# A change to a kernel

A Trainium2 kernel in raw Bass for eight cores. Each change is traced through the code before it is run; then its result is given, and at the end why.

## The inputs

From the reference program:

~~~python
kernel_name = 'mk_early_fusion_d1_tok_img1024_r4_94bd29'
~~~

The reference program's inputs, by name, type and shape, before any split over the cores:

~~~text
x: float32 [32, 3, 96, 96]
txt: float32 [32, 32, 256]
L0_tok_W: float32 [256, 768]
L0_tok_b: float32 [256]
L0_tok_pos_embd: float32 [1, 36, 256]
L0_attn_Wqkv: float32 [768, 256]
L0_attn_Wg: float32 [16, 256]
L0_attn_bg: float32 [16]
L0_attn_Wb: float32 [16, 256]
L0_attn_bb: float32 [16]
L0_attn_Wout: float32 [256, 256]
L0_ffn_router_w: float32 [256, 8]
L0_ffn_w1: float32 [8, 256, 256]
L0_ffn_w2: float32 [8, 256, 256]
L0_ffn_shared_gate_up: float32 [256, 512]
L0_ffn_shared_down: float32 [256, 256]
L0_ffn_shared_gate_w: float32 [256, 1]
~~~

## The kernel

This version passes the check below. Parts that the changes do not touch are left out, as marked.

~~~python
from contextlib import ExitStack
import concourse.bass as bass
from concourse import mybir
F32 = mybir.dt.float32
I32 = mybir.dt.int32
U32 = mybir.dt.uint32
ALU = mybir.AluOpType
ACT = mybir.ActivationFunctionType
AX = mybir.AxisListType
P = 128
CORES = 8
B_ALL = 32
B = B_ALL // CORES
D = 256
KD = D // P
H, DH = 16, 16
# ... lines 17 to 19 left out
KP = PD // P
E = 8
# ... lines 22 to 24 left out
STEPS = (PATCHES, TXT)
TILES = len(STEPS)
TOK = tuple(B * s for s in STEPS)
TOK_MAX = max(TOK)
PARTS = tuple(-(-t // P) for t in TOK)
DIMS = DH // KD
SUB = tuple(t // n for t, n in zip(TOK, PARTS))
C = 4
HALVES = 2
ROWS = DH // HALVES
LANES = B * H
assert HALVES * LANES == P
QUAD = H * HALVES
QUADS = P // QUAD
TURNS = ROWS // QUADS
CHUNKS = tuple(s // C for s in STEPS)
CHUNK0 = (0, CHUNKS[0])
# ... lines 42 to 45 left out
KEYS_END, QUERIES_END = (NEWTON, NEWTON + ROOT_STEPS), (NEWTON + ROOT_STEPS,) * TILES
RSTD_BANK, GATE_BANK, PAIR_BANK, QK_BANK = (4, 6), (7, 7), (0, 0), (5, 7)
PAIRS_AT = (0, CHUNKS[0] * KK)
NORMS_AT = ((0, STEPS[0]), (2 * STEPS[0], 2 * STEPS[0] + STEPS[1]))
NORMS = 2 * sum(STEPS)
FIRST_NORMS = STEPS[0]
# ... lines 52 to 60 left out
PIECE = KP // PIECES
UNITS = E + 2
UP_BANKS = 3
SUMS_AT = (9,)
FIRST_DOWN = (4, 5, 0, 6, 1, 2, 3, 7, E)
DOWN_BEFORE = 6
EARLY = (2, 4)
LAST_UP = (0, 1, 2, 3, 4, E, E + 1, 5, 6, 7)
LAST_HIDDEN = tuple(u for u in LAST_UP if u <= E)
LAST_DOWN = (0, 1, 2, 3, 4, E, 5, 6, 7)
LAST_BANKS = (1, 2, 3, 4)
# ... lines 72 to 81 stand in the diff
def group_no(i, grp):
    return sum(len(g) for g in GROUPS[:i]) + grp
def cell_end(i, grp):
    a, b = GROUPS[i][grp]
    return min(b, a + CELL_MOST)
def largest_group(solves):
    return max(GROUPS[i][grp][1] - GROUPS[i][grp][0] for i, grp in solves)
def group_of(i, c):
    return next(n for n, (a, b) in enumerate(GROUPS[i]) if a <= c < b)
SUMS = (((0, 4), (4, 7)), ((0, 4),))
SUM_END = tuple(g[-1][1] for g in SUMS)
SUM0 = (0, len(SUMS[0]))
READS = 2
OLAST0 = (0, CHUNKS[0] - SUM_END[0])
WARM_PIECE, WARM_MEAN = (9, 2, 3), 2
WARM_OUT, WARM_TURN, WARM_NORM = 10, 3, 5
# ... lines 98 to 109 stand in the diff
    with ExitStack() as ctx:
        def sb(name, shape, dt=F32):
            return ctx.enter_context(nc.sbuf_tensor(name, shape, dt))
        def per_tile(name, shape_of, dt=F32):
            return [sb(f"{name}{i}", shape_of(i), dt) for i in range(TILES)]
        def sem(name):
            return ctx.enter_context(nc.semaphore(name))
        cst = sb("cst", [P, CONSTS])
        patch_room = sb("patch_room", [P, KP * (D + TOK[0])])
# ... lines 119 to 144 left out
        def heads(n, i, order="p (b k t) -> p b k t"):
            at = KD * (n * TOK[i] + (5 * TOK[0] if i else 0))
            return heads_room[:, at:at + KD * TOK[i]].rearrange(order, b=B, k=KD)
        q_s, k_s, q_sq, k_sq = ([heads(n, i) for i in range(TILES)] for n in range(4))
        v_s = [heads(4, i, "p (k b t) -> p k b t") for i in range(TILES)]
        kk_prod = per_tile("kk_prod", lambda i: [P, B, KD, CHUNKS[i], KK])
        qk_prod = per_tile("qk_prod", lambda i: [P, B, KD, CHUNKS[i], QK])
# ... lines 152 to 154 left out
        kin, qin = (per_tile(n, lambda i: [P, DH, STEPS[i]]) for n in ("kin", "qin"))
        vin = per_tile("vin", lambda i: [P, STEPS[i], ROWS])
        n2, inv, newt = (sb(n, [P, NORMS]) for n in ("n2", "inv", "newt"))
        bits = sb("bits", [P, FIRST_NORMS], I32)
        key_norms = [inv[:, NORMS_AT[i][0]:NORMS_AT[i][0] + STEPS[i]] for i in range(TILES)]
        query_norms = [inv[:, NORMS_AT[i][1]:NORMS_AT[i][1] + STEPS[i]] for i in range(TILES)]
        beta_v = per_tile("beta_v", lambda i: [P, STEPS[i]])
        gam = per_tile("gam", lambda i: [P, CHUNKS[i], C, C + 1])
        gi = per_tile("gi", lambda i: [P, CHUNKS[i], C, C])
        beta_i = per_tile("beta_i", lambda i: [P, CHUNKS[i], C])
        first_k, first_q = (per_tile(n, lambda i: [P, CHUNKS[i], C]) for n in ("first_k", "first_q"))
        bgi, gq = (per_tile(n, lambda i: [P, CHUNKS[i], C, C]) for n in ("bgi", "gq"))
        A = per_tile("A", lambda i: [P, CHUNKS[i], C, C])
        X = per_tile("X", lambda i: [P, CHUNKS[i], C, ROWS + DH])
        dve_room = sb("dve_room", [P, largest_group(DVE_SOLVES), C - 1, ROWS + DH])
        pool_room = sb("pool_room", [P, largest_group(POOL_SOLVES), C - 1, ROWS + DH])
        kend = per_tile("kend", lambda i: [P, CHUNKS[i], DH, C])
        qdec = per_tile("qdec", lambda i: [P, CHUNKS[i], DH, C])
        PQ = per_tile("PQ", lambda i: [P, CHUNKS[i], C, C])
        S = sb("S", [P, sum(CHUNKS), ROWS, DH])
        prod = sb("prod", [P, ROWS, C, DH + 1])
        W = per_tile("W", lambda i: [P, CHUNKS[i], ROWS, C])
        terms = sb("terms", [P, ROWS, DH, C + 1])
        read = sb("read", [P, max(CHUNKS), DH + C, ROWS, C])
        def read_slots(i, c):
            flat = read[:, c].rearrange("p x r k -> p (x r k)")
            if c < SUM_END[i]:
                return flat.rearrange("p (x r k) -> p x r k", r=ROWS, k=C)
            return flat.rearrange("p (r k x) -> p x r k", r=ROWS, k=C)
        o_lane = per_tile("o_lane", lambda i: [P, ROWS, STEPS[i]])
# ... lines 185 to 202 left out
        hs = [room[:, 0:(E + 1) * KD * TOK[i]].rearrange("p (e k t) -> p e k t", e=E + 1, k=KD)
              for i, room in enumerate((heads_room, patch_room))]
# ... lines 205 to 207 left out
        bank = [ctx.enter_context(nc.psum_tensor(f"bank{n}", [P, 512], F32)) for n in range(8)]
        VAR, RSTD, LOGITS = TOK_MAX, 256, 400
        def stats(phase, i):
            return bank[5 if (phase, i) == (0, 1) else 0]
        def kk_sums(i):
            return bank[PAIR_BANK[i]][:, PAIRS_AT[i]:PAIRS_AT[i] + CHUNKS[i] * KK]
        def qk_sums(i):
            return bank[QK_BANK[i]][:, 0:CHUNKS[i] * QK]
        def cell_operands(i, grp):
            a, b = GROUPS[i][grp][0], cell_end(i, grp)
# ... lines 218 to 223 stand in the diff
            a, b = LANE_DIMS[i][part]
            return bank[n][:, 0:KD * (b - a) * STEPS[i]].rearrange("p (k j t) -> p k j t", k=KD, j=b - a)
        def value_block(i):
            return bank[VALUE_BANK][:, 0:KD * QUADS * STEPS[i]].rearrange("p (k r t) -> p k r t", k=KD, r=QUADS)
        def by_batch(n, i):
            return bank[n][:, 0:KD * TOK[i]].rearrange("p (k b t) -> p k b t", k=KD, b=B)
        (ld_const, ld_wk, ld_wvg, ld_wq, ld_txt, ld_out, ld_router, ld_up, ld_down, ld_shared) = (
            sem(n) for n in ("ld_const", "ld_wk", "ld_wvg", "ld_wq", "ld_txt", "ld_out", "ld_router",
                             "ld_up", "ld_down", "ld_shared"))
        comb_stored, comb_in = sem("comb_stored"), sem("comb_in")
        ld_patch = [sem(f"ld_patch{n}") for n in range(PIECES)]
        ld_wpatch = [sem(f"ld_wpatch{n}") for n in range(PIECES)]
        out_stored = [sem(f"out_stored{i}") for i in range(TILES)]
        (pe_patch, pe_mean, pe_var, pe_rstd, pe_k, pe_q, pe_gate, pe_v, pe_klanes, pe_vlanes, pe_qlanes, pe_n2, pe_kk, pe_qk, pe_lane_rstd, pe_sums, pe_turned, pe_wout,
         pe_router, pe_up, pe_down, pe_last_down, pe_h1) = (
            sem(n) for n in ("pe_patch", "pe_mean", "pe_var", "pe_rstd", "pe_k", "pe_q", "pe_gate", "pe_v", "pe_klanes", "pe_vlanes",
                             "pe_qlanes", "pe_n2",
# ... lines 241 to 250 stand in the diff
                             "pool_xk", "pool_solve", "pool_X", "pool_kend", "pool_gq", "pool_qdec", "pool_read",
                             "pool_hw"))
        (dve_const, dve_h, dve_xc, dve_vare, dve_x2, dve_kkp, dve_n2, dve_z, dve_newton, dve_beta, dve_gi, dve_bgi,
         dve_first, dve_A, dve_xk, dve_solve, dve_X, dve_PQ, dve_prod, dve_w, dve_terms, dve_S, dve_o,
         dve_h1, dve_lg, dve_z9, dve_route, dve_comb, dve_hprod, dve_hw, dve_out, dve_scaled, dve_acc) = (
            sem(n) for n in ("dve_const", "dve_h", "dve_xc", "dve_vare", "dve_x2", "dve_kkp", "dve_n2", "dve_z",
                             "dve_newton", "dve_beta", "dve_gi", "dve_bgi", "dve_first", "dve_A", "dve_xk", "dve_solve",
                             "dve_X", "dve_PQ", "dve_prod", "dve_w", "dve_terms", "dve_S", "dve_o",
                             "dve_h1", "dve_lg", "dve_z9", "dve_route", "dve_comb", "dve_hprod", "dve_hw",
                             "dve_out", "dve_scaled", "dve_acc"))
# ... lines 261 to 267 stand in the diff
                eng.wait_ge(dve_first, i + 1)
                eng.tensor_tensor(X[i][:, a:b, :, ROWS:], kin[i].rearrange("p j (n c) -> p n c j", c=C)[:, a:b],
                                  first_k[i][:, a:b].unsqueeze(3).to_broadcast([P, b - a, C, DH]), ALU.mult)\
                   .then_inc(keys_done, 1)
            def product(s):
                left = C - 1 - s
                if s == 0:
# ... lines 275 to 285 stand in the diff
                eng.wait_ge(product_done, at * (C - 1) + s + 1)
                eng.tensor_tensor(X[i][:, a:b, s + 1:C], X[i][:, a:b, s + 1:C], room[:, 0:b - a, 0:left],
                                  ALU.subtract).then_inc(done, 1)
            return [keys] + [part for s in range(C - 1) for part in (lambda s=s: product(s), lambda s=s: subtract(s))]
        def key_products(eng, i, done):
            eng.wait_ge(act_k, i + 1)
            k = k_s[i].rearrange("p b k (n c) -> p (b k) n c", c=C)
            out = kk_prod[i][:].rearrange("p b k n s -> p (b k) n s")
            for c in range(1, C):
                at = c * (c - 1) // 2
                eng.tensor_tensor(out[:, :, :, at:at + c],
                                  k[:, :, :, c:c + 1].to_broadcast([P, B * KD, CHUNKS[i], c]), k[:, :, :, 0:c],
                                  ALU.mult).then_inc(done, 1)
        @block.sync
        def _(sp):
            for n in range(PIECES):
                at = slice(n * PIECE, (n + 1) * PIECE)
                sp.dma_start(xin[:, at], patches[:, at]).then_inc(ld_patch[n], 16)
# ... lines 304 to 306 left out
            sp.wait_ge(pe_qk, TILES)
# ... lines 308 to 315 left out
            sp.wait_ge(pe_v, TILES)
            sp.wait_ge(comb_stored, 16)
            sp.dma_start(wq_room[:, 0:(E + 1) * TOK[0]], comb_d.rearrange("t e -> (t e)").unsqueeze(0)
                         .to_broadcast([P, (E + 1) * TOK[0]])).then_inc(comb_in, 16)
            for i in range(TILES):
# ... lines 321 to 325 left out
            for i in range(TILES):
                sp.wait_ge(out_stored[i], 16)
        @block.tensor
        def _(pe):
            def matmuls(dst, pairs, done=None):
                for n, (l, r) in enumerate(pairs):
                    mm = pe.matmul(dst, l, r, start=(n == 0), stop=(n == len(pairs) - 1))
                if done is not None:
                    mm.then_inc(done, 1)
# ... lines 335 to 340 left out
            def attended_means(i):
                matmuls(bank[4][:, 0:TOK[i]],
# ... lines 343 to 351 left out
            def deviations(i):
                s = SUB[i]
                pe.wait_ge(pool_rstd, norm_no(1, i) + 1)
                for part in range(PARTS[i]):
                    matmuls(stats(1, i)[:, RSTD + part * s:RSTD + (part + 1) * s],
                            [(rstd[i][:, part:part + 1].to_broadcast([s, P]), ident[0:s, 0:s])],
                            pe_rstd if part == PARTS[i] - 1 else None)
# ... lines 359 to 361 left out
            def lane_deviations(i):
                t, s = STEPS[i], SUB[i]
                def of(col):
                    def pairs(b):
                        part, first = divmod(b * t, s)
                        return [(col[:, part:part + 1].to_broadcast([s, QUAD]), ident[0:s, first:first + t])]
# ... lines 368 to 374 left out
            def project(i, m, blk):
                t, first = TOK[i], m * D + blk * P
# ... lines 377 to 387 left out
            def gates(i):
# ... lines 389 to 393 left out
                for m in range(2):
                    first = 3 * D + m * QUAD
# ... lines 396 to 400 left out
            def key_lanes(i, part):
# ... lines 402 to 406 left out
                else:
                    pe.wait_ge(act_k, TILES)
                    pe.wait_ge(v_in, TILES)
                dims_by_lane(i, part, KEY_BANK, k_s[i], pe_klanes)
            def query_lanes(i, part):
                if i == 0 and part == 0:
                    pe.wait_ge(act_qsq, TILES)
                elif i == 0:
                    pe.wait_ge(act_ksq, TILES)
                else:
                    pe.wait_ge(act_q, TILES)
                    pe.wait_ge(q_in, 1)
                dims_by_lane(i, part, QUERY_BANK, q_s[i], pe_qlanes)
            def dims_by_lane(i, part, banks, of, done):
# ... lines 421 to 426 left out
                mm.then_inc(done, 1)
# ... lines 428 to 435 left out
            def key_products(i):
                pe.wait_ge((dve_kkp, pool_kkp)[i], C - 1)
                if i == 1:
                    pe.wait_ge(dve_A, C - 1)
# ... lines 440 to 443 left out
            def other_norms(i, m, done=None):
# ... lines 445 to 447 left out
                at = NORMS_AT[i][m] - FIRST_NORMS
                head_sums(bank[NORM_BANK[1]][:, at:at + STEPS[i]], lambda b, blk: (k_sq, q_sq)[m][i][:, b, blk], done)
            def query_products(i):
                pe.wait_ge(pool_qkp, (i + 1) * C)
                if i == 0:
                    pe.wait_ge(dve_vare, TILES)
                else:
                    pe.wait_ge(dve_z, TILES)
                head_sums(qk_sums(i), lambda b, blk: qk_prod[i][:, b, blk].rearrange("p n s -> p (n s)"), pe_qk)
            def output_sums(i, n):
                a, b = SUMS[i][n]
                pe.wait_ge(pool_read, READS * (CHUNK0[i] + b))
                if n:
                    pe.wait_ge(act_sums, SUM0[i] + n)
# ... lines 462 to 466 left out
            def heads_turned(i):
                pe.wait_ge(act_sums, SUM0[i] + len(SUMS[i]))
                pe.wait_ge(dve_o, OLAST0[i] + CHUNKS[i] - SUM_END[i])
                by_turn = bank[4][:, 0:TURNS * TOK[i]].rearrange("p (q b t) -> p q b t", q=TURNS, b=B)
# ... lines 471 to 476 left out
            def attention_out(i):
                t = TOK[i]
                pe.wait_ge(act_turned, i + 1)
                pe.wait_ge(act_centred, TURNS)
                for blk in range(KD):
                    matmuls(bank[7][:, blk * t:(blk + 1) * t],
                            [(wo[:, n, blk * P:(blk + 1) * P], o_heads[i][:, n]) for n in range(TURNS)],
                            pe_wout if blk == KD - 1 else None)
            def router(i):
# ... lines 486 to 491 left out
                for part in range(PARTS[i]):
                    at = LOGITS + part * 16
                    matmuls(bank[LOGITS_BANK[i]][0:s, at:at + E + 1],
# ... lines 495 to 508 left out
            def first_up(u):
                if u < UP_BANKS:
                    pe.wait_ge(dve_terms, CHUNKS[0])
                    pe.wait_ge((q_in, q_in, k_in)[u], LANES_DONE[1])
                else:
# ... lines 514 to 516 left out
                    else:
                        pe.wait_ge(act_hs, old + 1)
                if u < EARLY[0]:
                    pe.wait_ge(dve_xc, norm_no(1, 0) + 1)
                else:
                    pe.wait_ge(dve_x2, 1)
                up(0, u, bank[1 + u % UP_BANKS], xc[0] if u < EARLY[0] else x2[0])
            def down(n):
                e, t = FIRST_DOWN[n], TOK[0]
# ... lines 526 to 532 stand in the diff
                    pe.wait_ge(dve_hw, e - POOL_WEIGHTS + 1)
                for blk in range(KD):
                    cols = slice(blk * P, (blk + 1) * P)
                    for f in range(KD):
                        mm = pe.matmul(bank[5 + blk][:, 0:t], wd[:, e, f, cols] if e < E else wsd[:, f, cols],
                                       hs[0][:, e, f, :], start=(n == 0 and f == 0), stop=(n == E and f == KD - 1))
                if n == E:
                    mm.then_inc(pe_down, 1)
            def last_up(n):
                u = LAST_UP[n]
                if n < len(LAST_BANKS):
                    if LAST_BANKS[n] == 4:
                        pe.wait_ge(dve_h1, TILES)
                    if n == 0:
                        pe.wait_ge(act_hs, E + 1)
                        pe.wait_ge(dve_hprod, 1)
                else:
# ... lines 550 to 552 left out
                    elif old == E + 1:
                        pe.wait_ge(dve_hprod, TILES)
                    else:
                        pe.wait_ge(act_hs, E + 2 + LAST_HIDDEN.index(old))
                if u < EARLY[1]:
                    pe.wait_ge(dve_xc, norm_no(1, 1) + 1)
                else:
                    pe.wait_ge(dve_x2, TILES)
                up(1, u, bank[LAST_BANKS[n % len(LAST_BANKS)]], xc[1] if u < EARLY[1] else x2[1])
            def last_down(n):
# ... lines 563 to 567 left out
                if e == E:
                    pe.wait_ge(dve_hprod, TILES)
                else:
                    pe.wait_ge(act_hs, E + 2 + LAST_HIDDEN.index(e))
                matmuls(bank[5 + n % 2][0:TOK[1], 0:D],
                        [(hprod[1][:, f, :] if e == E else hs[1][:, e, f, :],
                          wd[:, e, f, :] if e < E else wsd[:, f, :]) for f in range(KD)], pe_last_down)
            def last_tokens_turned():
                for blk in range(KD):
                    tr = pe.transpose(bank[7][0:TOK[1], blk * P:(blk + 1) * P], h1[1][:, blk, :], ident)
                tr.then_inc(pe_h1, 1)
            def warm(n):
                for _ in range(n):
                    pe.matmul(bank[3][:, 0:P], mean_w[:], mean_w[:], start=True, stop=True)
# ... lines 582 to 675 left out
        def _(act):
            act.preload_act_table_set("silu_and_others")
            for n in range(PIECES):
                at = slice(n * PIECE, min((n + 1) * PIECE, KP - 1))
                act.dma_start(wp[:, at], w_patch[:, at]).then_inc(ld_wpatch[n], 16)
# ... lines 681 to 683 left out
            def squares(phase, i):
                n = norm_no(phase, i)
                act.wait_ge(dve_xc, n + 1)
                act.activation(sq[i][:], xc[i][:], ACT.Square).then_inc(act_sq, 1)
            def deviations(i):
                act.wait_ge(dve_x2, i + 1)
                act.activation(rstd_all[i][:], stats(1, i)[:, RSTD:RSTD + TOK[i]], ACT.Copy).then_inc(act_rstd, 1)
            def lane_deviations(i):
                t = STEPS[i]
                sums = bank[RSTD_BANK[i]]
                act.wait_ge(pe_lane_rstd, i + 1)
                act.activation(rstd_l[i][:], sums[:, 0:t], ACT.Copy).then_inc(act_lane_rstd, 1)
# ... lines 696 to 701 left out
            def projected(dst, at, i, ready, done):
                act.wait_ge(ready, i + 1)
                act.activation(dst[i].rearrange("p b k t -> p k b t"), by_batch(at, i), ACT.Copy).then_inc(done, 1)
# ... lines 705 to 712 left out
            def values(i):
                act.wait_ge(pe_v, i + 1)
                act.activation(v_s[i], by_batch(VALUE_BANK, i), ACT.Copy).then_inc(act_v, 1)
            def lanes(dst, i, part, banks, ready, done):
                act.wait_ge(ready, (i and LANES_DONE[i - 1]) + part + 1)
                by_dim = dst[i][:].rearrange("p (k j) t -> p k j t", k=KD)
                act.activation(by_dim[:, :, slice(*LANE_DIMS[i][part])], lane_block(banks[i][part], i, part), ACT.Copy)\
                   .then_inc(done, 1)
# ... lines 721 to 724 left out
            def value_lanes(i):
                act.wait_ge(pe_vlanes, i + 1)
                act.activation(vin[i][:].rearrange("p t (k r) -> p k r t", k=KD), value_block(i), ACT.Copy)\
                   .then_inc(v_in, 1)
            def gates(i):
# ... lines 730 to 735 left out
                act.activation(gate[i][:], gate_t[i][:], ACT.Copy, scale=0.5, bias=0.5).then_inc(act_gate, 1)
            def decay(i, c):
                g = CHUNK0[i] + c
                if g == sum(CHUNKS) - 1:
# ... lines 740 to 742 left out
                act.activation(terms[:, :, :, C], S[:, g], ACT.Copy, scale=gam[i][:, c, C - 1, 0:1])\
                   .then_inc(act_decay, 1)
            def negated_values(i, c):
                g = CHUNK0[i] + c
                grp = group_of(i, c)
                if (i, grp) in DVE_SOLVES:
                    act.wait_ge(dve_X, (DVE_SOLVES.index((i, grp)) + 1) * (C - 1))
                else:
                    act.wait_ge(pool_X, (POOL_SOLVES.index((i, grp)) + 1) * (C - 1))
                if g > 1:
                    act.wait_ge(dve_w, g)
                act.activation(prod[:, :, :, DH], X[i][:, c, :, 0:ROWS].rearrange("p c r -> p r c"), ACT.Copy,
                               scale=-1.0).then_inc(act_neg, 1)
            def cells(i, grp):
                a, b = GROUPS[i][grp][0], cell_end(i, grp)
                keys, ends = cell_operands(i, grp)
                if (i, grp) in DVE_SOLVES:
                    act.wait_ge(dve_X, (DVE_SOLVES.index((i, grp)) + 1) * (C - 1))
                else:
                    act.wait_ge(pool_X, (POOL_SOLVES.index((i, grp)) + 1) * (C - 1))
                act.wait_ge(pool_kend, group_no(i, grp) + 1)
                if grp or i:
# ... lines 765 to 771 stand in the diff
                a, b = SUMS[i][n]
                act.wait_ge(pe_sums, SUM0[i] + n + 1)
# ... lines 774 to 779 stand in the diff
                    act.activation(sq[n][:].rearrange("p k t -> p (k t)")[:, 0:D], wo[:, n], ACT.Copy, scale=1.0 / D,
                                   accum_out=wo_mean[:, n:n + 1]).then_inc(act_wmean, 1)
            def output_weights_centred():
                for n in range(TURNS):
                    act.wait_ge(act_wmean, TURNS)
                    act.activation(wo[:, n], wo[:, n], ACT.Identity, scale=-1.0, bias=wo_mean[:, n:n + 1])\
                       .then_inc(act_centred, 1)
            def heads_turned(i):
                act.wait_ge(pe_turned, i + 1)
                act.activation(o_heads[i][:], bank[4][:, 0:TURNS * TOK[i]].rearrange("p (q t) -> p q t", q=TURNS),
                               ACT.Copy).then_inc(act_turned, 1)
            def hidden(e):
                if e < EARLY[0]:
                    act.wait_ge(dve_scaled, e + 1)
                    src = hs[0][:, e]
                else:
                    act.wait_ge(pe_up, e + 1)
                    src = blocks(1 + e % UP_BANKS, 0)
                act.activation(hs[0][:, e], src, ACT.Silu).then_inc(act_hs, 1)
            def last_hidden(e):
                n = LAST_UP.index(e)
# ... lines 801 to 806 left out
                act.activation(hs[1][:, e], src, ACT.Silu).then_inc(act_hs, 1)
            def last_tokens_turned():
                act.wait_ge(pe_h1, 1)
                act.activation(out_s[1][:], bank[7][0:TOK[1], 0:D], ACT.Copy).then_inc(act_h1, 1)
            def route_tanh(i):
                act.wait_ge(dve_z9, 2 * (i + 1))
                act.activation(t9[i][:], z9[i][:], ACT.Tanh, scale=0.5).then_inc(act_t9, 1)
            squares(0, 0)
            squares(0, 1)
# ... lines 816 to 826 left out
            cells(0, 0)
# ... lines 828 to 831 left out
            for c in range(CHUNKS[0]):
                if c:
                    negated_values(0, c)
                    decay(0, c)
                if c == 1:
                    act.preload_act_table_set("sqrt_and_others")
                    roots()
                    act.preload_act_table_set("silu_and_others")
                for _ in range(LANES_PLAN[c]):
                    late.pop(0)()
# ... lines 842 to 866 stand in the diff
            for e in LAST_HIDDEN[:5]:
                last_hidden(e)
            route_tanh(1)
            last_tokens_turned()
            for e in LAST_HIDDEN[5:]:
                last_hidden(e)
        @block.gpsimd
        def _(pool):
            pool.memset(minus_half[:], -0.5).then_inc(pool_const, 1)
            for i in range(TILES):
# ... lines 877 to 884 left out
            def query_products(i):
# ... lines 886 to 889 left out
                for c in range(C):
                    at = c * (c + 1) // 2
                    pool.tensor_tensor(out[:, :, :, at:at + c + 1],
                                       q[:, :, :, c:c + 1].to_broadcast([P, B * KD, CHUNKS[i], c + 1]),
                                       k[:, :, :, 0:c + 1], ALU.mult).then_inc(pool_qkp, 1)
            def by_chunk(ap):
                return ap.rearrange("p j (n c) -> p n c j", c=C)
            def wide(ap, width):
                return ap.unsqueeze(3).to_broadcast([*ap.shape, width])
            def by_dim(ap):
                return ap.rearrange("p j (n c) -> p n j c", c=C)
            def over_dims(ap):
                return ap.unsqueeze(2).to_broadcast([P, ap.shape[1], DH, C])
            def decays(i):
                n = CHUNKS[i]
# ... lines 905 to 910 left out
                for c in range(1, C):
                    pool.wait_ge(pool_gam, i * C + c)
                    pool.tensor_tensor(gam[i][:, :, c, 0:c + 1], gam[i][:, :, c - 1, 0:c + 1],
                                       alpha[:, :, c:c + 1].to_broadcast([P, n, c + 1]), ALU.mult).then_inc(pool_gam, 1)
            def value_weights(i):
                pool.wait_ge(act_gate, i + 1)
                pool.tensor_tensor(beta_v[i][:], gate[i][:, 1], rstd_l[i][:], ALU.mult).then_inc(pool_beta, 1)
            def values(i, grp):
                a, b = GROUPS[i][grp]
                pool.wait_ge(v_in, i + 1)
                pool.wait_ge(pool_beta, i + 1)
                pool.tensor_tensor(X[i][:, a:b, :, 0:ROWS], vin[i][:].rearrange("p (n c) r -> p n c r", c=C)[:, a:b],
                                   wide(beta_v[i][:].rearrange("p (n c) -> p n c", c=C)[:, a:b], ROWS), ALU.mult)\
                    .then_inc(pool_xv, 1)
            def last_keys(i, grp):
# ... lines 926 to 928 left out
                pool.tensor_tensor(kend[i][:, a:b], by_dim(kin[i])[:, a:b], over_dims(gi[i][:, a:b, C - 1]), ALU.mult).then_inc(pool_kend, 1)
            def query_decays(i):
                inv_q = query_norms[i].rearrange("p (n c) -> p n c", c=C)
                pool.wait_ge(dve_newton, QUERIES_END[i])
                pool.tensor_tensor(first_q[i][:], gam[i][:, :, :, 0], inv_q, ALU.mult).then_inc(pool_gq, 1)
                pool.wait_ge(dve_gi, i + 1)
                pool.tensor_tensor(gq[i][:], gi[i][:], wide(inv_q, C), ALU.mult).then_inc(pool_gq, 1)
            def queries(i, grp):
# ... lines 937 to 939 left out
                pool.tensor_tensor(qdec[i][:, a:b], by_dim(qin[i])[:, a:b], over_dims(first_q[i][:, a:b]), ALU.mult).then_inc(pool_qdec, 1)
            def read_out(i, c):
# ... lines 942 to 948 left out
                if g == 0:
                    pool.memset(read_slots(0, 0)[:, 0:DH], 0.0).then_inc(pool_read, 1)
                else:
# ... lines 952 to 954 left out
                    shape = [P, DH, ROWS, C]
                    pool.tensor_tensor(read_slots(i, c)[:, 0:DH],
                                       S[:, g].rearrange("p r j -> p j r").unsqueeze(3).to_broadcast(shape),
                                       qdec[i][:, c].unsqueeze(2).to_broadcast(shape), ALU.mult).then_inc(pool_read, 1)
# ... lines 959 to 961 left out
                shape = [P, C, ROWS, C]
                pool.tensor_tensor(read_slots(i, c)[:, DH:DH + C],
                                   W[i][:, c].rearrange("p r s -> p s r").unsqueeze(3).to_broadcast(shape),
                                   PQ[i][:, c].unsqueeze(2).to_broadcast(shape), ALU.mult).then_inc(pool_read, 1)
            def weighted(e):
                pool.wait_ge(act_hs, e + 1)
                pool.wait_ge(comb_in, 16)
                pool.tensor_tensor(hs[0][:, e], hs[0][:, e], cb[:, e].unsqueeze(1).to_broadcast([P, KD, TOK[0]]),
                                   ALU.mult).then_inc(pool_hw, 1)
# ... lines 971 to 1001 left out
            todo = prepare + [lambda e=e: weighted(e) for e in range(POOL_WEIGHTS)]
# ... lines 1003 to 1010 left out
        def _(dve):
# ... lines 1012 to 1016 left out
            dve.tensor_copy(dims_of[:].rearrange("p j (h g) -> p j h g", g=HALVES),
                            ident.rearrange("p (h j) -> p j h", j=DIMS).unsqueeze(3)
                            .to_broadcast([P, DIMS, H, HALVES])).then_inc(dve_const, 1)
# ... lines 1020 to 1045 left out
            def gate_logits(i):
# ... lines 1047 to 1049 left out
                dve.tensor_tensor(gate_z[i][:], bank[GATE_BANK[i]][:, 0:2 * t].rearrange("p (m t) -> p m t", m=2),
                                  rstd_l[i][:].unsqueeze(1).to_broadcast([P, 2, t]), ALU.mult).then_inc(dve_z, 1)
            def guarded(turn):
                width = (FIRST_NORMS, NORMS - FIRST_NORMS)[turn]
                at = turn * FIRST_NORMS
# ... lines 1055 to 1062 left out
            def first_inverse_norms():
                squares, guess, half_step = (ap[:, 0:FIRST_NORMS] for ap in (n2, inv, newt))
                def step(k, run):
                    def part():
                        if k:
                            dve.wait_ge(dve_newton, k)
                        else:
                            dve.wait_ge(dve_n2, 1)
                        run().then_inc(dve_newton, 1)
# ... lines 1072 to 1076 left out
            def other_inverse_norms():
                squares, guess, half_step = (ap[:, FIRST_NORMS:NORMS] for ap in (n2, inv, newt))
                def step(k, run):
                    def part():
                        if k == 0:
                            dve.wait_ge(dve_n2, 2)
                        elif k == 1:
                            dve.wait_ge(act_root, 1)
                        else:
                            dve.wait_ge(dve_newton, NEWTON + k)
                        run().then_inc(dve_newton, 1)
# ... lines 1088 to 1092 left out
            def couplings(i):
# ... lines 1094 to 1096 left out
                def betas():
                    dve.wait_ge(dve_newton, KEYS_END[i])
                    dve.wait_ge(act_gate, i + 1)
                    dve.tensor_tensor(beta_i[i][:], gate[i][:, 1].rearrange("p (n c) -> p n c", c=C), inv_k,
                                      ALU.mult).then_inc(dve_beta, 1)
                def decays():
                    dve.wait_ge(pool_gam, (i + 1) * C)
                    dve.tensor_tensor(gi[i][:], gam[i][:, :, :, 1:C + 1],
                                      inv_k.unsqueeze(2).to_broadcast([P, n, C, C]), ALU.mult).then_inc(dve_gi, 1)
                def first():
                    dve.wait_ge(dve_beta, i + 1)
                    dve.tensor_tensor(first_k[i][:], gam[i][:, :, :, 0], beta_i[i][:], ALU.mult).then_inc(dve_first, 1)
                def weighted_decays():
                    dve.wait_ge(dve_gi, i + 1)
                    dve.tensor_tensor(bgi[i][:], gi[i][:], beta_i[i][:].unsqueeze(3).to_broadcast([P, n, C, C]),
                                      ALU.mult).then_inc(dve_bgi, 1)
                def with_products():
                    dve.wait_ge(dve_bgi, i + 1)
                    dve.wait_ge(pe_kk, i + 1)
                    for c in range(1, C):
                        at = c * (c - 1) // 2
                        dve.tensor_tensor(A[i][:, :, c, 0:c], kk[:, :, at:at + c], bgi[i][:, :, c, 0:c], ALU.mult)\
                           .then_inc(dve_A, 1)
                return [betas, decays, first, weighted_decays, with_products]
            def query_couplings(i):
                qk = qk_sums(i).rearrange("p (n s) -> p n s", s=QK)
                def couple(c):
                    at = c * (c + 1) // 2
# ... lines 1125 to 1128 left out
                    dve.tensor_tensor(PQ[i][:, :, 0:c + 1, c], qk[:, :, at:at + c + 1], gq[i][:, :, c, 0:c + 1],
                                      ALU.mult).then_inc(dve_PQ, 1)
# ... lines 1131 to 1135 left out
            def chunk(i, c, fill):
                g = CHUNK0[i] + c
                shape = [P, ROWS, C, DH]
                grp = group_of(i, c)
                first = c == GROUPS[i][grp][0]
                if g:
                    dve.wait_ge(dve_S, g + 1)
                if first and (i, grp) in DVE_SOLVES:
                    dve.wait_ge(dve_X, (DVE_SOLVES.index((i, grp)) + 1) * (C - 1))
                elif first:
                    dve.wait_ge(pool_X, (POOL_SOLVES.index((i, grp)) + 1) * (C - 1))
# ... lines 1147 to 1176 left out
                shape = [P, ROWS, DH, C]
                dve.tensor_tensor(terms[:, :, :, 0:C], W[i][:, c].unsqueeze(2).to_broadcast(shape),
                                  ends.unsqueeze(1).to_broadcast(shape), ALU.mult)\
                   .then_inc(dve_terms, 1)
                fill()
                dve.wait_ge(dve_terms, g + 1)
                if g:
                    dve.wait_ge(act_decay, g)
# ... lines 1185 to 1196 left out
            def routing(i):
                s, n, r = SUB[i], PARTS[i], sum(ROUTE[:i])
                shape = [s, n, E]
# ... lines 1200 to 1202 left out
                    def part():
                        dve.wait_ge(dve_route, r + 2 * n + after)
                        run().then_inc(dve_route, 1)
                    return part
                def logits():
                    dve.wait_ge(pe_router, i + 1)
                    dve.tensor_copy(lg[i][:], bank[LOGITS_BANK[i]][0:s, LOGITS:LOGITS + 16 * n].rearrange("p (h e) -> p h e", h=n)
                                    [:, :, 0:E + 1]).then_inc(dve_lg, 1)
                def largest(part):
                    dve.wait_ge(dve_lg, i + 1)
# ... lines 1213 to 1222 left out
                def denominators():
                    dve.wait_ge(act_t9, i + 1)
                    dve.tensor_scalar(den[i][:], t, -1.0, 1.0, ALU.mult, ALU.add).then_inc(dve_route, 1)
                def weights():
                    dve.wait_ge(dve_route, r + ROUTE[i])
                    dve.tensor_tensor(comb[i][:, :, 0:E], chosen[i][:], rsum[i][:].unsqueeze(2).to_broadcast(shape),
                                      ALU.mult).then_inc(dve_comb, 1)
                return [
# ... lines 1231 to 1244 left out
                    step(7, lambda: dve.tensor_tensor(chosen[i][:], ex[i][:], mask[i][:], ALU.mult)),
# ... lines 1246 to 1248 left out
            def shared_product(i):
                if i == 0:
                    count, src = UNITS, bank[1 + (E + 1) % UP_BANKS]
                    dve.wait_ge(act_hs, E + 1)
                else:
                    n = LAST_UP.index(E + 1)
                    count, src = UNITS + n + 1, bank[LAST_BANKS[n % len(LAST_BANKS)]]
                    dve.wait_ge(act_hs, E + 2 + LAST_HIDDEN.index(E))
                dve.wait_ge(pe_up, count)
                dve.tensor_tensor(hprod[i][:], src[:, 0:KD * TOK[i]].rearrange("p (k t) -> p k t", k=KD), hs[i][:, E],
                                  ALU.mult).then_inc(dve_hprod, 1)
            def weighted(e):
                if e == E:
                    dve.wait_ge(dve_hprod, 1)
                else:
                    dve.wait_ge(act_hs, e + 1)
                dve.wait_ge(comb_in, 16)
                dve.tensor_tensor(hs[0][:, e], hprod[0][:] if e == E else hs[0][:, e],
                                  cb[:, e].unsqueeze(1).to_broadcast([P, KD, TOK[0]]), ALU.mult).then_inc(dve_hw, 1)
            def final():
                t = TOK[0]
                dve.wait_ge(pe_down, 1)
                for blk in range(KD):
                    ins = dve.tensor_tensor(out_s[0][:, blk], bank[5 + blk][:, 0:t], h1[0][:, blk], ALU.add)
                ins.then_inc(dve_out, 1)
            def scaled(i, e):
                if i == 0:
                    count, at = e + 1, 1 + e % UP_BANKS
                    if e == 0:
                        dve.wait_ge(pe_qlanes, LANES_DONE[1])
                else:
                    n = LAST_UP.index(e)
                    count, at = UNITS + n + 1, LAST_BANKS[n % len(LAST_BANKS)]
                dve.wait_ge(pe_up, count)
                dve.wait_ge(act_rstd, i + 1)
                dve.tensor_tensor(hs[i][:, e], blocks(at, i),
                                  rstd_all[i][:].unsqueeze(1).to_broadcast([P, KD, TOK[i]]), ALU.mult)\
                   .then_inc(dve_scaled, 1)
            def added(n):
                e = LAST_DOWN[n]
                dve.wait_ge(pe_last_down, n + 1)
                if n == 0:
                    dve.wait_ge(act_h1, 1)
                    dve.wait_ge(dve_comb, TILES)
                else:
                    dve.wait_ge(dve_acc, n)
                dve.scalar_tensor_tensor(out_s[1][:], bank[5 + n % 2][0:TOK[1], 0:D], comb[1][:, 0, e:e + 1],
                                         out_s[1][:], ALU.mult, ALU.add).then_inc(dve_acc, 1)
            patch_tokens()
            centred(0)
            centred(1)
# ... lines 1300 to 1306 stand in the diff
            for part in keys_norms[:2] + [lambda: variance(0, 1)] + keys_norms[2:] + couplings(0):
                part()
            for n, part in enumerate(solving(0, 0)):
                part()
                if n == 2:
                    gate_logits(1)
            gaps = [[[[] for _ in range(5)] for _ in range(CHUNKS[i])] for i in range(TILES)]
            def spread(parts, places):
                for part, (i, c, gap) in zip(parts, places, strict=True):
                    gaps[i][c][gap].append(part)
            def free(i, first, gaps_of=range(5)):
                return [(i, c, gap) for c in range(first, CHUNKS[i]) for gap in gaps_of]
            gaps[0][1][0].append(lambda: guarded(1))
            spread(other_norms, [(0, 1, 0)] + [(0, 1, 4)] * 3)
            spread(solving(0, 1), [(0, 1, 1), (0, 1, 1), (0, 1, 3), (0, 1, 3), (0, 1, 4), (0, 2, 0), (0, 2, 1)])
            spread(query_couplings(0), [(0, 2, 4)] * C)
            parts = couplings(1) + solving(1, 0)
            spread(parts, free(0, FILL_FROM)[:len(parts)])
            spread(query_couplings(1), [(0, 7, 1), (0, 7, 2), (0, 7, 3), (0, 7, 4)])
# ... lines 1326 to 1333 stand in the diff
                gaps[1][at][gap].append(lambda c=c: outputs(1, c))
            for i in range(TILES):
                for c in range(CHUNKS[i]):
                    turn = iter(gaps[i][c])
                    def fill():
                        for part in next(turn):
                            part()
                    chunk(i, c, fill)
            for c in range(SUM_END[1] + len(OUTPUTS_AT), CHUNKS[1]):
                outputs(1, c)
            for e in range(POOL_WEIGHTS + len(WEIGHTS_AT), E):
# ... lines 1345 to 1359 left out
def kernel(x, txt, L0_tok_W, L0_tok_b, L0_tok_pos_embd, L0_attn_Wqkv, L0_attn_Wg, L0_attn_bg, L0_attn_Wb, L0_attn_bb,
# ... lines 1361 to 1367 left out
    def blocked(w):
        return a(w).reshape(-1, P, w.shape[-1]).transpose(1, 0, 2)
# ... lines 1370 to 1381 left out
    by_row = w_v.reshape(H, HALVES, ROWS, D).transpose(2, 0, 1, 3).reshape(D, D)
# ... lines 1383 to 1410 left out
~~~

## The check

Each version is built for the chip and then run in the instruction-level simulator with its race detector on. The run must end, and the outputs must be finite and agree with the reference within bounds. A version can fail by a data race, a semaphore race, a deadlock, NaN or inf, wrong values, a read of memory that it has not written, or a refusal by the build. The simulator fills memory that was never written with NaN and refuses most reads of bytes that still belong to an earlier tile.

## Change 1, to the kernel above

~~~diff
--- before.py
+++ after.py
@@ -72,10 +72,10 @@
 GROUPS = (((0, 3), (3, 6), (6, 9)), ((0, 3), (3, 8)))
 DVE_SOLVES = ((0, 0), (0, 1), (1, 0))
 POOL_SOLVES = ((0, 2), (1, 1))
-CELL_BANK = {(0, 0): 6, (0, 1): 1, (0, 2): 2, (1, 0): 5, (1, 1): 6}
+CELL_BANK = {(0, 0): 6, (0, 1): 1, (0, 2): 2, (1, 0): 5, (1, 1): 7}
 CELL_GROUPS = tuple(CELL_BANK)
 CELL_MOST = 512 // (2 * C * DH)
-CELLS_AT = {(0, 2): (0, 1), (0, 5): (0, 2), (0, 8): (1, 0), (1, 2): (1, 1)}
+CELLS_AT = {(0, 2): (0, 1), (0, 5): (0, 2), (0, 8): (1, 0)}
 LANE_DIMS = (((0, 6), (6, DIMS)), ((0, DIMS),))
 LANES_DONE = tuple(sum(len(p) for p in LANE_DIMS[:i + 1]) for i in range(TILES))
 KEY_BANK, QUERY_BANK, VALUE_BANK = ((1, 2), (3,)), ((1, 2), (1,)), 3
@@ -98,12 +98,11 @@
 POOL_AHEAD = 1
 LANES_PLAN = (0, 3, 2, 0, 0, 0, 0, 0, 0)
 PREPARE_PLAN = (1, 3, 3, 2, 2, 2, 1, 0, 3)
-ACT_PLAN = (0, 1, 3, 4, 2, 1, 1, 0)
-POOL_PLAN = (5, 1, 0, 0, 0, 1, 0, 0)
+POOL_PLAN = (5, 1, 0, 0, 0, 1, 1, 0)
 FILL_FROM = 3
 POOL_CLEARED = 1 + 2 * TILES
 POOL_WEIGHTS = 4
-WEIGHTS_AT = ((6, 0), (6, 3), (6, 4))
+WEIGHTS_AT = ((5, 1), (5, 3), (5, 4))
 OUTPUTS_AT = {4: (6, 1)}
 def fused_block(nc, patches, txt, consts, w_patch, w_qkvg, w_out, w_router, w_up, w_down, w_shared_up,
                 w_shared_down, outs):
@@ -218,6 +217,12 @@
             at = (b - a) * C * DH
             keys, ends = (bank[CELL_BANK[i, grp]][:, n * at:(n + 1) * at] for n in range(2))
             return (keys.rearrange("p (n c j) -> p n c j", c=C, j=DH), ends.rearrange("p (n j c) -> p n j c", j=DH, c=C))
+        def bank_room(n, first):
+            chunks, left = largest_group(DVE_SOLVES), C - 1
+            flat = bank[n][:, first:first + chunks * left * (ROWS + DH)]
+            return flat.rearrange("p (n s x) -> p n s x", n=chunks, s=left)
+        solve_room = (dve_room, bank_room(4, 0), bank_room(0, 128))
+        pairs_kept = bank[0][:, 352:352 + CHUNKS[1] * C * C].rearrange("p (n c s) -> p n c s", c=C, s=C)
         def blocks(n, i):
             return bank[n][:, 0:KD * TOK[i]].rearrange("p (k t) -> p k t", k=KD)
         def lane_block(n, i, part):
@@ -241,10 +246,10 @@
                              "pe_kk", "pe_qk", "pe_lane_rstd", "pe_sums", "pe_turned", "pe_wout", "pe_router", "pe_up", "pe_down",
                              "pe_last_down", "pe_h1"))
         (act_sq, act_rstd, act_k, act_q, act_v, k_in, v_in, q_in, act_ksq, act_qsq, act_lane_rstd, act_guard, act_cells, act_root, act_tanh, act_gate, act_neg,
-         act_decay, act_sums, act_turned, act_t9, act_hs, act_h1, act_wmean, act_centred) = (
+         act_decay, act_sums, act_turned, act_t9, act_hs, act_h1, act_wmean, act_centred, act_pairs) = (
             sem(n) for n in ("act_sq", "act_rstd", "act_k", "act_q", "act_v", "k_in", "v_in", "q_in", "act_ksq", "act_qsq", "act_lane_rstd",
                              "act_guard", "act_cells", "act_root", "act_tanh", "act_gate", "act_neg", "act_decay", "act_sums", "act_turned", "act_t9",
-                             "act_hs", "act_h1", "act_wmean", "act_centred"))
+                             "act_hs", "act_h1", "act_wmean", "act_centred", "act_pairs"))
         (pool_const, pool_rstd, pool_kkp, pool_qkp, pool_gam, pool_beta, pool_xv, pool_xk, pool_solve, pool_X,
          pool_kend, pool_gq, pool_qdec, pool_read, pool_hw) = (
             sem(n) for n in ("pool_const", "pool_rstd", "pool_kkp", "pool_qkp", "pool_gam", "pool_beta", "pool_xv",
@@ -261,7 +266,7 @@
         block = ctx.enter_context(nc.Block())
         def norm_no(phase, i):
             return phase * TILES + i
-        def solves(eng, i, grp, at, keys_done, product_done, done, room):
+        def solves(eng, i, grp, at, keys_done, product_done, done, room, pairs=None):
             a, b = GROUPS[i][grp]
             def keys():
                 eng.wait_ge(k_in, LANES_DONE[i])
@@ -275,11 +280,13 @@
                     eng.wait_ge(dve_A, (i + 1) * (C - 1))
                     eng.wait_ge(keys_done, at + 1)
                     eng.wait_ge(pool_xv, group_no(i, grp) + 1)
+                    if pairs is not None:
+                        eng.wait_ge(act_pairs, C - 1)
                 if at or s:
                     eng.wait_ge(done, at * (C - 1) + s)
                 shape = [P, b - a, left, ROWS + DH]
                 eng.tensor_tensor(room[:, 0:b - a, 0:left], X[i][:, a:b, s:s + 1].to_broadcast(shape),
-                                  A[i][:, a:b, s + 1:C, s].unsqueeze(3).to_broadcast(shape), ALU.mult)\
+                                  (A[i] if pairs is None else pairs)[:, a:b, s + 1:C, s].unsqueeze(3).to_broadcast(shape), ALU.mult)\
                    .then_inc(product_done, 1)
             def subtract(s):
                 left = C - 1 - s
@@ -526,7 +533,7 @@
                 if n == 0:
                     pe.wait_ge(ld_down, 16)
                     pe.wait_ge(dve_PQ, TILES * C)
-                    pe.wait_ge(dve_terms, CHUNKS[0] + cell_end(1, 1))
+                    pe.wait_ge(dve_terms, CHUNKS[0] + cell_end(1, 0))
                 if e < POOL_WEIGHTS:
                     pe.wait_ge(pool_hw, e + 1)
                 else:
@@ -765,7 +772,7 @@
                     act.wait_ge(dve_PQ, (i + 1) * C)
                     act.wait_ge(q_in, LANES_DONE[1])
                 if (i, grp) == (1, 1):
-                    act.wait_ge(dve_terms, GROUPS[0][0][1])
+                    act.wait_ge(dve_lg, 1)
                 act.activation(ends, kend[i][:, a:b], ACT.Copy).then_inc(act_cells, 1)
                 act.activation(keys, X[i][:, a:b, :, ROWS:], ACT.Copy).then_inc(act_cells, 1)
             def sums(i, n):
@@ -774,6 +781,10 @@
                 act.activation(o_lane[i][:, :, a * C:b * C].rearrange("p r (n c) -> p n r c", c=C),
                                bank[4][:, 0:(b - a) * ROWS * C].rearrange("p (n r c) -> p n r c", r=ROWS, c=C),
                                ACT.Copy).then_inc(act_sums, 1)
+            def pairs():
+                act.wait_ge(dve_A, TILES * (C - 1))
+                for s in range(C - 1):
+                    act.activation(pairs_kept[:, :, s + 1:C, s], A[1][:, :, s + 1:C, s], ACT.Copy).then_inc(act_pairs, 1)
             def output_weight_means():
                 act.wait_ge(ld_out, 16)
                 for n in range(TURNS):
@@ -842,25 +853,26 @@
                 if (0, c) in CELLS_AT:
                     cells(*CELLS_AT[0, c])
                 if c == SUMS[0][0][1]:
+                    pairs()
                     output_weight_means()
                     output_weights_centred()
                 if c == SUMS[0][0][1] + 2:
                     sums(0, 0)
             sums(0, 1)
             heads_turned(0)
-            todo = [lambda: deviations(0), lambda: hidden(0), lambda: hidden(1),
-                    lambda: route_tanh(0), *(lambda e=e: hidden(e) for e in range(2, E + 1)), lambda: sums(1, 0)]
+            ahead = {1: [lambda: squares(1, 0)], 2: [lambda: hidden(0)]}
+            behind = {1: [lambda: deviations(0)],
+                      2: [lambda: route_tanh(0), lambda: hidden(1), lambda: hidden(2), lambda: cells(1, 1), lambda: hidden(3),
+                          lambda: hidden(4)],
+                      3: [lambda: hidden(5), lambda: hidden(6)], 4: [lambda: hidden(7), lambda: hidden(E)],
+                      5: [lambda: sums(1, 0)]}
             for c in range(CHUNKS[1]):
                 negated_values(1, c)
-                if c == 1:
-                    squares(1, 0)
+                for part in ahead.get(c, ()):
+                    part()
                 decay(1, c)
-                if (1, c) in CELLS_AT:
-                    cells(*CELLS_AT[1, c])
-                for _ in range(ACT_PLAN[c]):
-                    todo.pop(0)()
-            for part in todo:
-                part()
+                for part in behind.get(c, ()):
+                    part()
             heads_turned(1)
             squares(1, 1)
             deviations(1)
@@ -1300,7 +1312,8 @@
             variance(0, 0)
             key_products(dve, 0, dve_kkp)
             def solving(i, grp):
-                return solves(dve, i, grp, DVE_SOLVES.index((i, grp)), dve_xk, dve_solve, dve_X, dve_room)
+                at = DVE_SOLVES.index((i, grp))
+                return solves(dve, i, grp, at, dve_xk, dve_solve, dve_X, solve_room[at], pairs_kept if i else None)
             guarded(0)
             keys_norms, other_norms = first_inverse_norms(), other_inverse_norms()
             gate_logits(0)
@@ -1326,8 +1339,7 @@
             spread([lambda: outputs(0, 7), lambda: outputs(0, 8)], [(0, 8, 1), (0, 8, 2)])
             parts = ([lambda: attended(0), lambda: residual(0), lambda: variance(1, 0), lambda: normalised(0),
                       *(lambda e=e: scaled(0, e) for e in range(EARLY[0]))] + routing(0))
-            spread(parts, [(1, 0, 1), (1, 0, 3), (1, 0, 4), (1, 1, 1), (1, 1, 3), (1, 1, 4)]
-                   + ([(1, 2, 0)] * 3 + [(1, 2, 1)] * 4 + sorted(free(1, 2, range(2, 5)) * 2 + free(1, 3) * 3))[:len(parts) - 6])
+            spread(parts, [(1, 0, 1), (1, 0, 3), (1, 0, 4), (1, 1, 1), (1, 1, 3)] + [(1, 1, 4)] * 9 + [(1, 2, 0)] * (len(parts) - 14))
             spread([lambda e=e: weighted(e) for e in range(POOL_WEIGHTS, POOL_WEIGHTS + len(WEIGHTS_AT))],
                    [(1, *at) for at in WEIGHTS_AT])
             for c, (at, gap) in OUTPUTS_AT.items():
~~~

### Trace

1. The hunks, in order.
 - Constants: `CELL_BANK[(1,1)]` goes from 6 to 7, `(1,2): (1,1)` leaves `CELLS_AT`, `ACT_PLAN` goes, `POOL_PLAN` and `WEIGHTS_AT` move.
 - `bank_room`, `solve_room` and `pairs_kept`: views of banks 4 and 0, with `dve_room` first in `solve_room`.
 - New semaphore `act_pairs`.
 - `solves`: new parameter `pairs`, a wait on `act_pairs`, and a switched operand.
 - PE `down`: the `dve_terms` wait falls from `cell_end(1, 1)` to `cell_end(1, 0)`.
 - ACT `cells(1,1)`: the wait on `dve_terms` becomes a wait on `dve_lg`.
 - ACT: new `pairs()`, and a reordered tile-1 loop.
 - DVE: `solving` takes rooms by index, and the tile-0 routing parts are packed earlier.

2. Shapes. PATCHES and TXT are on lines left out. `GROUPS` gives CHUNKS = (9, 8), so STEPS = (36, 32), TOK = (144, 128), PARTS = (2, 1), SUB = (72, 128). ROWS = 8, DH = 16. `largest_group(DVE_SOLVES)` is 3, so `bank_room` spans 3·3·24 = 216 floats: bank 4 columns 0..215 and bank 0 columns 128..343. `pairs_kept` takes 8·16 = 128 floats, bank 0 columns 352..479. All are inside 512.

3. Are the operands legal? The product writes fp32 to PSUM, with X and A from SBUF, or with X from SBUF and `pairs_kept` from PSUM in solve (1,0). The subtraction has X from SBUF and the room from PSUM. Each has at most one PSUM tensor input, which the Trainium skill's PSUM page allows VectorE. `pool_room` remains SBUF for GpSimd, and `pairs` is None there. A call without the new arguments keeps its default. Legality closes.

4. Values in `pairs_kept`: s = 0 writes rows 1..3, s = 1 rows 2..3, s = 2 row 3 (`s + 1:C`). `product(s)` reads exactly `s + 1:C, s`. `act_pairs` reaches 3 = C−1 before the s = 0 product reads. `dve_A` at 6 covers both tiles' A. Every read element is written first.

5. Does `pairs()` deadlock ACT? It runs at tile-0 chunk c = `SUMS[0][0][1]` = 4, after `negated_values(0,4)` and `decay(0,4)`. It waits for `dve_A` = 6. `couplings(1)` has 5 parts and starts at `FILL_FROM` = 3: gaps (0,3,0) to (0,3,4). `with_products` is the fifth, in (0,3,4), which is before DVE chunk 4. Its needs are `pe_kk` 2, `dve_bgi` 2 and act_gate, all before. Then `solving(1,0)` keys lands at (0,4,0), product 0 at (0,4,1). At (0,4,1) DVE blocks on `act_pairs` = 3. ACT must by then have passed `negated_values(0,4)`, which needs `dve_X` or `pool_X` for group (0,1) and `dve_w` 4, and `decay(0,4)`, whose waits are on left-out lines 740 to 742. Chunk 4's S is state made by chunk 3's update, and `terms[..., C]` must have been consumed by chunk 3's reduction. Both precede (0,4,1) on DVE. `dve_w` = 4 is the count from chunks 0 to 3. Chunk 4's own DVE work waits for `act_neg` and `act_decay`, neither behind `pairs()`. `CELLS_AT` has no (0,4), so no cells wait intervenes. No cycle appears.

6. Bank 4, solve (0,1), DVE gaps in chunks 1 and 2. Other users of bank 4: `RSTD_BANK[0]` = 4, holding the tile-0 lane deviations, read by ACT before `act_lane_rstd`; `output_sums`; `heads_turned`; `attended_means`. Are the lane deviations finished? The solve waits for `pool_xv` of its group, and `values` waits for `pool_beta`, made after `act_gate`, whose gate logits use `rstd_l[0]`. That chain closes ACT's read. Next, `output_sums(0,0)` needs `pool_read` ≥ 2·4 = 8, so chunk 3's read-out. That read-out multiplies `W[0][:, 3]`, produced by DVE in chunk 3, after gap (0,2,1) where the last subtract sits. DVE is waited transitively through `pool_read`. Bank 4 closes.

7. Bank 0 against solve (1,0) and `pairs_kept`. `PAIR_BANK` = (0, 0): the pair sums sit at columns 0 and 9·6 = 54, up to 54+48 = 102, read by DVE in `with_products`. ACT starts writing bank 0 after `dve_A` = 6, so those reads are complete, and PE's sums precede through `pe_kk`. Stats of phase 0 use bank 0 for tile 0, long past. Phase-1 stats in bank 0 come after `attended`, placed at (1,0,1) on DVE; `solving(1,0)`'s 7 parts occupy (0,4,0) to (0,5,1), earlier.

8. ACT and DVE both in bank 0 during the solve? DVE's product 0 waits for all three ACT copies, and no later ACT access of bank 0 is due in that window. Does `FIRST_DOWN` or `first_up` use bank 0? `first_up` uses 1 + u % 3, `down` uses 5 and 6. No PE write to bank 0 meets it. VAR = 144 and LOGITS = 400 overlap these columns, but only later: `variance(1,0)` sits at (1,0,4). PE's variance sums follow `attended` output, itself behind `heads_turned(0)` and so behind `dve_o`, past the last subtract at (0,5,1).

9. Bank 7 for cells (1,1). Occupants on the printed lines: `GATE_BANK` (7, 7), `QK_BANK[1]` = 7, `attention_out(0)` at columns 0..287, and later `last_tokens_turned` and `attention_out(1)`. `LOGITS_BANK` is left out. The operands take (8−3)·64·2 = 640 floats unless capped: `CELL_MOST` = 512/128 = 4, so `cell_end(1,1)` = min(8, 7) = 7 and the size is 512, the whole bank. ACT waits for `dve_lg` ≥ 1, `logits()` of tile 0. That follows `pe_router` 1, which follows x2 of tile 0, which consumes `attention_out(0)` in `attended(0)`. Hence attention's bank-7 data has been read. The query sums of tile 1 are read by `query_couplings(1)` at (0,7,·), and `cells` waits for `dve_PQ` = 8 too.

10. When are those cells read, and who overwrites them? Chunks 3..6 of tile 1 read `ends` and `keys` from bank 7. `attention_out(1)` waits for `act_turned` 2, after `heads_turned(1)`, which needs all outputs of tile 1, from chunks 0 to 7. So it is behind the reads. `last_tokens_turned` on PE needs h1[1], later still. Bank 6's `down` now shares with `(0,0)`=6 only, and bank 5 with (1,0), so `cell_end(1,0)` = 3 is the right count: `CHUNKS[0]` + 3 = 12.

11. ACT order in tile 1: `cells(1,1)` is in `behind[2]`, after `route_tanh(0)`, `hidden(1)` and `hidden(2)`. DVE's chunk 3 needs `act_cells`. What must DVE have done by end of chunk 2? The parts list is 4 + 2 + routing. Positions (1,0,1) to (1,1,3) hold five parts, through `scaled(0,0)`. `scaled(0,1)` and eight routing parts go to (1,1,4), the rest to (1,2,0). `hidden(0)` needs `dve_scaled` 1, at (1,1,3); in `ahead[2]` it precedes `decay(1,2)`, after `negated_values(1,2)`.

12. Routing's tanh in the middle: `denominators` waits for `act_t9` 1. Is it in (1,2,0)? `route_tanh(0)` comes after `decay(1,2)` on ACT. `dve_z9` must reach 2 before it. DVE enters chunk 2, whose first gap (1,2,0) can block on `act_t9`. ACT by then needs `negated_values(1,2)`: `dve_w` = 11, chunks 0..10 globally, done. `hidden(0)`: done. `decay(1,2)`: needs S[11] and free `terms`, both from chunk 1's end. Whether (1,1,4) comes before or after the state update, DVE would block there only if `denominators` sat within the first eight routing parts. Steps number 7 by `chosen`, late; `logits` is first, two `largest` follow for PARTS = 2, and more steps precede the tanh. Lines 1231 to 1244 are left out, so the exact index does not show. If it were in (1,1,4), ACT would have to pass `decay(1,2)`, needing chunk 1's state; that would stop only if the gap precedes the update. The split at nine looks aligned with it, but this stays unproved.

13. `squares(1,0)` in `ahead[1]` needs `dve_xc` 3 from `attended(0)` at (1,0,1); it is before `decay(1,1)`, as in the old order. `deviations(0)` in `behind[1]` waits `dve_x2` 1, at (1,1,1), and `pe_rstd` data is guarded by `act_rstd`'s DVE wait. `act.wait_ge(dve_x2, i + 1)` does not name `pe_rstd`; left-out lines may link them.

14. `hidden(2..4)` before chunk 3: `hidden(2)` waits `pe_up` 3. PE `first_up(2)` needs x2 and bank 3, free. `first_up(3)` reuses bank 1 after `dve_scaled`, already met. None needs chunk 3. `hidden(3)` follows `cells(1,1)`, so cells are not held behind it. PE's queue: `output_sums(1,0)` needs `pool_read` of tile 1's fourth chunk, and its place among ups and router is left out. `sums(1,0)` at ACT c = 5 holds `negated_values(1,6)` until `pe_sums`, which needs chunk 3's read-out and PE progress past any `first_up` or `down` ahead. `down(0)` takes expert 4, weighted by DVE at (1,5,1), needing `hidden(4)`, done at c = 2, so this is reachable.

15. Weighted experts: `WEIGHTS_AT` covers e = 4, 5, 6 in chunk 5; `hidden(5)` and `hidden(6)` come at ACT c = 3. `comb_in` depends on routing finished in (1,2,0) and a DMA. `weighted` writes `hs[0]` in `heads_room`, an alias whose earlier readers finished before `hidden`. `POOL_PLAN` sums to 7, as before: 5+1+0+0+0+1 = 7 against 5+1+1+1 = 8, so one more Pool weight is popped in the loop, at c = 6, where `hidden(1)` is ready.

16. Forecast: the riskiest new access is the shared PSUM scratch, above all DVE's room and ACT's copies in bank 0, closed by `eng.wait_ge(act_pairs, C - 1)` and `act.wait_ge(dve_A, TILES * (C - 1))`. The routing gap of step 12 leaves some deadlock risk on unseen lines. The printed lines show no fault, so a pass is expected.

Verdict before the run: it passes the check (chance of passing: 69 in 100).

### Result

The version passed the check. It also gave the right result on a Trainium2 chip.

## Why change 1 passed

A near version read memory that it had not written, or went out of bounds:

~~~text
RuntimeError: Attempt to read data for sbuf tensor A1 (id: 77) accessed memory that's partially uninitialized
~~~

From that version to this one:

~~~diff
--- before.py
+++ after.py
@@ -282,5 +282,5 @@
                     eng.wait_ge(pool_xv, group_no(i, grp) + 1)
                     if pairs is not None:
-                        eng.wait_ge(act_pairs, 1)
+                        eng.wait_ge(act_pairs, C - 1)
                 if at or s:
                     eng.wait_ge(done, at * (C - 1) + s)
@@ -784,5 +784,6 @@
             def pairs():
                 act.wait_ge(dve_A, TILES * (C - 1))
-                act.activation(pairs_kept, A[1][:], ACT.Copy).then_inc(act_pairs, 1)
+                for s in range(C - 1):
+                    act.activation(pairs_kept[:, :, s + 1:C, s], A[1][:, :, s + 1:C, s], ACT.Copy).then_inc(act_pairs, 1)
             def output_weight_means():
                 act.wait_ge(ld_out, 16)
~~~

The new ACT copy moves tile 1's pair weights into PSUM, and it could most easily break on what it reads. In the printed code A is written only by `with_products`: `A[i][:, :, c, 0:c]` for c = 1 to 3, the part below the diagonal. This version's copy reads only `A[1][:, :, s + 1:C, s]` for s = 0, 1, 2, which is that same part, after `act.wait_ge(dve_A, TILES * (C - 1))`, a count of 6. The solve then reads that part of `pairs_kept` for its three chunks.

The near version copied `A[1][:]` whole, with its diagonal and upper entries. Its message names that tensor: sbuf tensor A1, "partially uninitialized". The rule that unwritten memory may as a rule not be read comes from the check.

Three copies raise `act_pairs` to 3, so the wait became `C - 1`. A count of 1 would let DVE start while later columns were still being copied (not run). It also keeps ACT's writes and DVE's scratch writes in bank 0 apart; the Trainium skill's PSUM page says that two engines on one bank and quadrant at once collide.

The trace in hindsight. The forecast was right. Step 4 decided it: it matched the copied slices to the product's slices and to `dve_A` at 6, though it did not quote the write in `with_products`.

False: step 15, "`POOL_PLAN` sums to 7, as before"; the new plan sums to 8, as its own next clause shows. Step 10, "shares with `(0,0)`=6 only"; `RSTD_BANK = (4, 6)` also puts tile 1's lane deviations in bank 6. Step 13, "guarded by `act_rstd`'s DVE wait"; that wait guards `rstd_all`, not the PE's sums. Step 6's list of bank 4's other users is incomplete: `LAST_BANKS` holds 4, so `last_up` writes it too, though only after `dve_h1` reaches 2.

Steps 5, 12, 13 and 14 rested partly on left-out lines, as did step 15's extra Pool weight. The pass settles step 12's deadlock doubt and step 13's missing link for the checked run.

To carry over. When a copy of a partly written tensor is added, compare the slice it reads with the slices its producers write, and make the consumer's wait reach the semaphore's count after the last copy that it reads and, in PSUM, after the last copy into a bank and quadrant that it uses.
